# A change to a kernel

A Trainium2 kernel in raw Bass. Each change is traced through the code before it is run; then its result is given, and at the end why.

## The inputs

From the reference program:

~~~python
kernel_name = 'mk_adj_preln_d1_adj_r2_308707'
_drawn_inputs = setup_inputs
def setup_inputs(seed: int=0):
    np.random.seed(seed)
    _w = jnp.asarray
    def _rec_inputs():
        import jax
        import jax.numpy as jnp
        _gk = jax.random.key(seed)
        x = -0.0005146 + 1 * jax.random.normal(jax.random.fold_in(_gk, 1), (8, 1024, 128), jnp.float32)
        _a = jax.random.bernoulli(jax.random.fold_in(_gk, 2), 0.00195312, (8, 1024, 1024))
        _a = jnp.logical_or(_a, jnp.swapaxes(_a, -1, -2))
        _a = jnp.logical_or(_a, jnp.eye(1024, dtype=bool))
        adj = _a.astype(jnp.int32)
        return (x, adj)
    x, adj = _rec_inputs()
    def _L0_gnn_setup():
        import jax, jax.numpy as jnp
        import numpy as np
        B, N, C, OUT, S = (4, 1024, 128, 128, 25)
        DENSITY = 0.008
        key = jax.random.key(seed)
        kA, kX, kW = jax.random.split(key, 3)
        A = jax.random.bernoulli(kA, DENSITY, (B, N, N)).astype(jnp.int32)
        X = jax.random.normal(kX, (B, N, C), dtype=jnp.float32)
        W = jax.random.normal(kW, (2 * C, OUT), dtype=jnp.float32) * np.float32(1.0 / np.sqrt(2 * C))
        b = jnp.zeros((OUT,), dtype=jnp.float32)
        return {'A': A, 'X': X, 'W': W, 'b': b}
    _L0_gnn_all = _L0_gnn_setup()
    _L0_gnn_in = {k: v for k, v in _L0_gnn_all.items() if k in ('W', 'b')}
    del _L0_gnn_all
    return {'x': x, 'adj': adj, 'L0_gnn_W': _L0_gnn_in['W'], 'L0_gnn_b': _L0_gnn_in['b']}
def setup_inputs(seed=0):
    import zlib
    import numpy as np
    out = dict(_drawn_inputs(seed))
    spreads = {'L0_gnn_b': (0.0, 0.1)}
    factors = {}
    for name, (base, spread) in spreads.items():
        noise = np.random.default_rng([zlib.crc32(name.encode()), seed]).standard_normal(out[name].shape)
        drawn = base * np.exp(spread * noise) if base else spread * noise
        out[name] = jnp.asarray(drawn.astype(out[name].dtype))
    for name, factor in factors.items():
        out[name] = (out[name] * factor).astype(out[name].dtype)
    return out
~~~

## The kernel

This version passes the check below. Lines that stand in the diff are not repeated here, as marked.

~~~python
import concourse.bass as bass
from concourse import mybir
from contextlib import ExitStack
F32 = mybir.dt.float32
BF16 = mybir.dt.bfloat16
I32 = mybir.dt.int32
ALU = mybir.AluOpType
ACT = mybir.ActivationFunctionType
AX = mybir.AxisListType
P = 128
EPS = 1e-5
KEEP = 25
STATIC = 4
PAIR = 2
MARK = 128.0
CUT = -4096.0
SEL = 4
PARTS = 3
def gnn_layer(nc, x, adj, w, b, out):
    B, N, C = x.shape
    NQ = N // P
    NT = 4
    GN = NT * P
    HQ = NQ // 2
    G = B * N // GN
    NP = STATIC // PAIR
    XB = 8
    adj_g = adj.rearrange("b (g t p) m -> p (b g) t m", t=NT, p=P)
    x_g = x.rearrange("b (g t p) c -> p (b g) t c", t=NT, p=P)
    out_g = out.rearrange("b (g t p) c -> p (b g) t c", t=NT, p=P)
    ctx = ExitStack()
    with ctx:
        def sb(name, shape, dt):
            return ctx.enter_context(nc.sbuf_tensor(name, shape, dt))
        def pb(name, shape, dt):
            return ctx.enter_context(nc.psum_tensor(name, shape, dt))
        def sem(name):
            return ctx.enter_context(nc.semaphore(name))
        adj_i = sb("adj_i", [P, 2, NT, N], I32)
        adj_a = sb("adj_a", [P, 2, NT, N], BF16)
        maskT = sb("maskT", [P, 2, NQ, GN], BF16)
        rank = sb("rank", [P, 2, NQ, GN], BF16)
        pick = sb("pick", [P, 2, STATIC, HQ, GN], BF16)
        pick_more = sb("pick_more", [P, SEL, GN], BF16)
        xs = sb("xs", [P, XB, NT, C], F32)
        h32 = sb("h32", [P, 2, NT, C], F32)
        hpart = sb("hpart", [P, 2, NQ, PARTS, C], BF16)
        hrest = sb("hrest", [P, NT, C], F32)
        hT = sb("hT", [P, 2, GN], F32)
        acc = sb("acc", [P, 2, NP, PAIR, GN], F32)
        agg = sb("agg", [P, 2, GN], F32)
        y = sb("y", [P, 2, NT, C], F32)
        stats = sb("stats", [P, NT, 6], F32)
        mv = sb("mv", [P, NT, 2], F32)
        std = sb("std", [P, NT], F32)
        rstd = sb("rstd", [P, NT], F32)
        nmr = sb("nmr", [P, NT], F32)
        eps_t = sb("eps_t", [P, 1], F32)
        w_t = sb("w_t", [P, 2, C], F32)
        b_t = sb("b_t", [1, C], F32)
        b_rest = sb("b_rest", [1, C], F32)
        b_row = sb("b_row", [1, PARTS, C], BF16)
        b_parts = sb("b_parts", [PARTS, C], BF16)
        id_b = sb("id_b", [P, P], BF16)
        id_f = sb("id_f", [P, P], F32)
# ... lines 66 to 82 stand in the diff
        flip = pb("flip", [P, GN], BF16)
        prefix = pb("prefix", [P, GN], F32)
        misc = pb("misc", [P, GN], F32)
        flip_odd = got[1][:, 0, :].bitcast(BF16)[:, 0:GN]
        prefix_odd = got[1][:, 1, :]
        adj_in = [sem("adj_in0"), sem("adj_in1")]
        adj_first = [sem(f"adj_first{t}") for t in range(NT)]
        x_first = sem("x_first")
        x_in = sem("x_in")
        w_in = sem("w_in")
        b_in = sem("b_in")
        zeroed = sem("zeroed")
# ... lines 95 to 101 stand in the diff
        prefix_done = sem("prefix_done")
        rank_done = sem("rank_done")
        rank_dve = sem("rank_dve")
        pick_done = sem("pick_done")
        got_done = sem("got_done")
        started = sem("started")
        max_done = sem("max_done")
        off_done = sem("off_done")
        sel_done = sem("sel_done")
        more_got = sem("more_got")
# ... lines 112 to 118 stand in the diff
        key_step = sem("key_step")
        more_done = sem("more_done")
        cut_prefix = sem("cut_prefix")
        cut_mask = sem("cut_mask")
        hT_psum = sem("hT_psum")
        hT_done = sem("hT_done")
        fin_done = sem("fin_done")
        y_done = sem("y_done")
        out_st = [sem("out_st0"), sem("out_st1")]
        ln = sem("ln")
        std_done = sem("std_done")
        h_done = sem("h_done")
        split_act = sem("split_act")
# ... lines 132 to 139 stand in the diff
                eng.wait_ge(s, v)
# ... lines 141 to 150 stand in the diff
            else:
                eng.wait_ge(max_done, NP * ((NQ - 1) * k + q - 1) + n + 1)
        def wait_apart(eng, s, v):
            eng.wait_ge(s, v)
            eng.sem_inc(passed, 1)
        def further_items(eng, par, item):
            active = eng.value_load(more[0:1, par, ACTIVE:ACTIVE + 1], min_val=0, max_val=NQ)
            with eng.If(active):
                with eng.Fori(0, active) as t:
                    key = eng.value_load(more[0:1, par, bass.ds(t, 1)], min_val=0, max_val=NQ * (P - STATIC) + NQ - 1)
                    with eng.Fori(0, key // NQ) as level:
                        item(key % NQ, level)
                eng.nop()
# ... lines 164 to 171 stand in the diff
                wait(sp, y_done, g - XB + 1)
                sp.dma_start(xs[:, g % XB, :, :], x_g[:, g, :, :]).then_inc(x_in, 16)
            sp.dma_start(xs[:, 0, :, :], x_g[:, 0, :, :]).then_inc(x_first, 16)
            for t in range(NT):
                sp.dma_start(adj_i[:, 0, t, :], adj_g[:, 0, t, :]).then_inc(adj_first[t], 16)
            sp.dma_start(xs[:, 1:4, :, :], x_g[:, 1:4, :, :]).then_inc(x_in, 16)
            load_adj(1)
            sp.dma_start(w_t[:, :, :], w.rearrange("(two p) o -> p two o", p=P)).then_inc(w_in, 16)
# ... lines 180 to 185 stand in the diff
            for k in range(G):
# ... lines 187 to 192 stand in the diff
                sp.wait_ge(out_st[par], 8 * G)
# ... lines 194 to 210 stand in the diff
            g_.memset(ones_b[:], 1.0).then_inc(consts, 1)
            g_.memset(eps_t[:], EPS).then_inc(consts, 1)
            g_.memset(one_t[:], 1.0).then_inc(consts, 1)
            g_.iota(level_neg[:], pattern=[[-1, P]], base=-int(MARK), channel_multiplier=0,
                    allow_small_or_imprecise_dtypes=True).then_inc(consts, 1)
            g_.iota(chunk_f[:], pattern=[[1, NQ]], base=0, channel_multiplier=0,
                    allow_small_or_imprecise_dtypes=True).then_inc(consts, 1)
            def part_of(g, n):
                return hpart[:, (g // 2) % 2, HQ * (g % 2):HQ * (g % 2 + 1), n, :]
            def rest_of_h(g):
                pool.wait_ge(split_act, 2 * g + 1)
                wait(pool, split_pool, 2 * g)
                g_.tensor_tensor(hrest[:], h32[:, g % 2, :, :], part_of(g, 0), ALU.subtract).then_inc(split_pool, 1)
            def third_part(g):
# ... lines 225 to 246 stand in the diff
            g_.tensor_tensor(b_rest[:], b_t[:], b_row[0:1, 0, :], ALU.subtract).then_inc(b_split, 1)
            pool.wait_ge(b_split, 2)
            g_.tensor_copy(b_row[0:1, 1, :], b_rest[:]).then_inc(b_split, 1)
            pool.wait_ge(b_split, 3)
            g_.tensor_tensor(b_t[:], b_rest[:], b_row[0:1, 1, :], ALU.subtract).then_inc(b_split, 1)
            pool.wait_ge(b_split, 4)
            g_.tensor_copy(b_row[0:1, 2, :], b_t[:]).then_inc(b_split, 1)
            for k in range(G):
# ... lines 255 to 271 stand in the diff
                nc.scalar.activation(maskT[:, g % 2, q, :], flip[:], ACT.Sign).then_inc(mask_done, counted)
            def ranks(g, q, counted=1):
                act.wait_ge(prefix_done, NQ * g + q + 1)
                wait(act, pick_done, STATIC * 2 * (g - 1))
                wait(act, agg_done, g - 1)
                nc.scalar.copy(rank[:, g % 2, q, :], prefix[:]).then_inc(rank_done, counted)
            def deviation(g):
                act.wait_ge(ln, LN_OPS * g + 2 * NT)
                nc.scalar.activation(std[:], mv[:, :, 1], ACT.Sqrt, bias=eps_t[:, 0:1]).then_inc(std_done, 1)
            def normalise(g, tiles=range(NT)):
                act.wait_ge(ln, LN_OPS * (g + 1))
                wait(act, hT_psum, g - 1)
                for t in tiles:
                    nc.scalar.activation(h32[:, g % 2, t, :], xs[:, g % XB, t, :], ACT.Relu,
                                         bias=nmr[:, t:t + 1], scale=rstd[:, t:t + 1]).then_inc(h_done, 1)
            def part_of(g, n):
                return hpart[:, (g // 2) % 2, HQ * (g % 2):HQ * (g % 2 + 1), n, :]
            def first_part(g):
                act.wait_ge(h_done, NT * (g + 1))
                wait(act, agg_done, g - 2)
                nc.scalar.copy(part_of(g, 0), h32[:, g % 2, :, :]).then_inc(split_act, 1)
            def second_part(g):
                act.wait_ge(split_pool, 2 * g + 1)
                nc.scalar.copy(part_of(g, 1), hrest[:]).then_inc(split_act, 1)
            def start_maxima(k, n):
                act.wait_ge(got_done, NP * NQ * k + n + 1)
                wait(act, agg_done, k - 1)
                nc.scalar.copy(acc[:, k % 2, n, :, :], got[n][:]).then_inc(started, 1)
            def turned_h(g):
                act.wait_ge(hT_psum, g + 1)
                wait(act, fin_done, g - 1)
                nc.scalar.copy(hT[:, g % 2, :], misc[:]).then_inc(hT_done, 1)
# ... lines 304 to 310 stand in the diff
                act.wait_ge(rank_dve, HQ)
                def item(chunk, level):
                    s = act.snap(sel, min_val=0, max_val=G * NQ * P)
                    wait_apart(act, sel_done, s + 1)
                    wait_apart(act, more_got, s + 1)
                    nc.scalar.activation(off_by[:, bass.ds(s % 2, 1), :], rank[:, g % 2, bass.ds(chunk, 1), :], ACT.Abs,
                                         bias=level_neg[:, bass.ds(level + STATIC, 1)]).then_inc(off_done, 1)
                    wait_apart(act, off_done, s + 1)
                    nc.scalar.activation(pick_more[:, bass.ds(s % SEL, 1), :], off_by[:, bass.ds(s % 2, 1), :], ACT.Relu,
                                         bias=one_t[:, 0:1], scale=-1.0).then_inc(sel_done, 1)
                    act.reg_add(sel, sel, 1)
                further_items(act, g % 2, item)
            sel = act.alloc_register("act_sel")
            act.reg_mov(sel, 0)
            act.sem_inc(sel_done, 2)
            act.wait_ge(consts, CONSTS)
            deviation(0)
            normalise(0)
            first_part(0)
            for t in range(NT):
                absolute(0, t)
            second_part(0)
# ... lines 333 to 341 stand in the diff
                ranks(0, q, counted=2)
                mask(1, q, counted=2)
                if q == 2:
                    second_part(1)
            for t in range(NT):
                absolute(2, t)
            for k in range(G):
                for q in range(NQ):
                    if q >= HQ and k + 1 < G:
                        ranks(k + 1, 2 * q - NQ)
                    if k + 2 < G:
                        mask(k + 2, q)
                    if q == 0:
                        for n in range(NP):
                            start_maxima(k, n)
# ... lines 357 to 362 stand in the diff
                    if q == 3:
                        turned_h(k)
                    if q < NT and k + 3 < G:
# ... lines 366 to 373 stand in the diff
                        if q >= NQ - 2:
                            first = 2 * (q - (NQ - 2))
                            normalise(k + 2, range(first, first + 2))
        @block.tensor
        def _(pe):
            pe.sem_inc(more_got, SEL)
            further = pe.alloc_register("pe_further")
            pe.reg_mov(further, 0)
# ... lines 382 to 388 stand in the diff
                elif q % 2 == 0:
                    wait(pe, mask_done, NQ * g + q)
                else:
                    wait(pe, mask_dve, HQ * g + q // 2)
                    bank = flip_odd
                for t in range(NT):
                    last = nc.tensor.transpose(bank[:, t * P:(t + 1) * P], adj_a[:, g % 2, t, q * P:(q + 1) * P], id_b[:])
                last.then_inc(flip_done, 1)
            def number(g, q):
                wait_masks(pe, g)
                bank = prefix
                if g > 0 or q % 2 == 0:
                    wait(pe, rank_done, NQ * g + q)
                else:
# ... lines 403 to 425 stand in the diff
                            pe.wait_ge(cut_mask, done + n)
                        for before in range(q):
                            nc.tensor.matmul(prefix[:], ones_b[:], maskT[:, g % 2, before, :], start=(before == 0), stop=False)
                        nc.tensor.matmul(prefix[:], tri_cut[:], maskT[:, g % 2, q, :], start=(q == 0), stop=True).then_inc(cut_prefix, 1)
                    pe.wait_ge(cut_mask, done + NQ)
                    pe.reg_add(cuts, cuts, NQ)
                pe.nop()
            def gather(k, q, n):
                if q % HQ == 0 and n == 0:
                    pe.wait_ge(split_pool, 2 * (k - k % 2 + q // HQ + 1))
                if q > 0:
                    wait_taken(pe, k, q - 1, n)
                elif k > 0:
                    wait_taken(pe, k - 1, NQ - 1, n)
                for i in range(PAIR):
                    j = PAIR * n + i
                    if q % HQ == 0:
                        pe.wait_ge(pick_done, STATIC * (2 * k + q // HQ) + j + 1)
                    for part in range(PARTS):
                        last = nc.tensor.matmul(got[n][:, i, :], hpart[:, (k // 2) % 2, q, part, :], pick[:, q // HQ, j, q % HQ, :],
                                                start=(part == 0), stop=(part == PARTS - 1))
                last.then_inc(got_done, 1)
            def gather_more(k):
                pe.wait_ge(split_pool, 2 * (k - k % 2 + 2))
                def item(chunk, level):
                    d = pe.snap(further, min_val=0, max_val=G * NQ * P)
                    pe.wait_ge(sel_done, d + 3)
                    pe.wait_ge(more_max, d + 1)
                    for part in range(PARTS):
                        last = nc.tensor.matmul(got_more[:], hpart[:, (k // 2) % 2, bass.ds(chunk, 1), part, :].rearrange("p o c -> p (o c)"),
                                                pick_more[:, bass.ds(d % SEL, 1), :], start=(part == 0), stop=(part == PARTS - 1))
                    last.then_inc(more_got, 1)
                    pe.reg_add(further, further, 1)
                further_items(pe, k % 2, item)
# ... lines 460 to 473 stand in the diff
                nc.tensor.matmul(misc[:].rearrange("p (t c) -> p t c", t=NT), ones_b[0:PARTS, :],
                                 b_parts[:].unsqueeze(1).to_broadcast([PARTS, NT, C]), start=True, stop=False)
                for t in range(NT):
                    o = misc[:, t * P:(t + 1) * P]
                    nc.tensor.matmul(o, hT[:, g % 2, t * P:(t + 1) * P], w_t[:, 0, :], start=False, stop=False)
# ... lines 479 to 495 stand in the diff
                if q + 1 < NQ:
                    number(0, q + 1)
                transpose(1, q)
            for k in range(G):
                for q in range(NQ):
                    if q >= HQ and k + 1 < G:
                        number(k + 1, 2 * q - NQ)
                    if k + 2 < G and k + q > 0:
                        transpose(k + 2, q)
                    gather(k, q, 0)
                    if q >= HQ and k + 1 < G:
                        number(k + 1, 2 * q - NQ + 1)
                    if k + q == 0:
                        pe.wait_ge(mask_dve, 2 * HQ)
                        pe.wait_ge(rank_dve, HQ)
# ... lines 511 to 522 stand in the diff
                        turn_h(k)
                        if k + 1 < G:
                            cut(k + 1)
            finish(G - 1)
        @block.vector
        def _(dve):
            v = nc.vector
            dve.sem_inc(more_max, 1)
            further = dve.alloc_register("dve_further")
            dve.reg_mov(further, 0)
            cuts = dve.alloc_register("dve_cuts")
            dve.reg_mov(cuts, 0)
            def moments_of_tiles(g):
                if g == 0:
                    dve.wait_ge(x_first, 16)
                else:
                    dve.wait_ge(x_in, 16 * (max(g, 3) - 2))
                for t in range(NT):
                    v.bn_stats(stats[:, t, :], xs[:, g % XB, t, :]).then_inc(ln, 1)
            def moments(g):
                wait(dve, std_done, g)
                for t in range(NT):
                    dve.wait_ge(ln, LN_OPS * g + t + 1)
                    v.bn_aggr(mv[:, t, :], stats[:, t, :]).then_inc(ln, 1)
            def scale_bias(g):
                dve.wait_ge(std_done, g + 1)
                wait(dve, h_done, NT * g)
                v.reciprocal(rstd[:], std[:]).then_inc(ln, 1)
                dve.wait_ge(ln, LN_OPS * g + 2 * NT + 1)
                v.scalar_tensor_tensor(nmr[:], mv[:, :, 0], -1.0, rstd[:], ALU.mult, ALU.mult).then_inc(ln, 1)
            def picks(g, half, levels):
                dve.wait_ge(rank_done, NQ * g + HQ * (half + 1))
                dve.wait_ge(rank_dve, HQ // 2 * (half + 1) if g == 0 else HQ)
                wait(dve, got_done, NP * (NQ * (g - 1) + HQ * (half + 1)))
# ... lines 557 to 565 stand in the diff
                    v.reduce_sum(more[0:1, g % 2, ACTIVE:ACTIVE + 1], some[:], AX.X)
                with nc.allow_low_precision(reason="a sum of NQ whole numbers up to P"):
# ... lines 568 to 575 stand in the diff
                        v.tensor_scalar(maskT[:, g % 2, q, :], prefix[:], CUT + KEEP - 1, None, ALU.is_le).then_inc(cut_mask, 1)
                    dve.reg_add(cuts, cuts, NQ)
                dve.nop()
            def maxima(k, q):
                for n in range(NP):
                    dve.wait_ge(got_done, NP * (NQ * k + q) + n + 1)
                    wait_taken(dve, k, q - 1, n)
                    v.tensor_tensor(acc[:, k % 2, n, :, :], acc[:, k % 2, n, :, :], got[n][:], ALU.max).then_inc(max_done, 1)
            def maxima_more(k, q):
                wait_taken(dve, k, q, NP - 1)
                total = dve.value_load(more[0:1, k % 2, TOTAL:TOTAL + 1], min_val=0, max_val=NQ * P)
                with dve.If(total):
                    with dve.Fori(0, total) as _:
                        d = dve.snap(further, min_val=0, max_val=G * NQ * P)
                        dve.wait_ge(more_got, d + 1 + SEL)
                        dve.wait_ge(more_max, d + 1)
                        v.tensor_tensor(acc[:, k % 2, 0, 0, :], acc[:, k % 2, 0, 0, :], got_more[:], ALU.max).then_inc(more_max, 1)
                        dve.reg_add(further, further, 1)
                    dve.nop()
                dve.wait_ge(more_max, dve.snap(further, min_val=0, max_val=G * NQ * P) + 1)
            def join(k):
                a = acc[:, k % 2]
                wait_taken(dve, k, NQ - 1, NP - 1)
                v.tensor_tensor(a[:, 0], a[:, 0], a[:, 1], ALU.max).then_inc(joined, 1)
                dve.wait_ge(joined, k + 1)
                v.tensor_tensor(agg[:, k % 2, :], a[:, 0, 0], a[:, 0, 1], ALU.max).then_inc(agg_done, 1)
            def output(g):
                dve.wait_ge(fin_done, g + 1)
                wait(dve, out_st[g % 2], 16 * (g // 2))
                v.scalar_tensor_tensor(y[:, g % 2, :, :], misc[:].rearrange("p (t c) -> p t c", t=NT), 0.0,
                                       xs[:, g % XB, :, :], ALU.max, ALU.add).then_inc(y_done, 1)
            def odd_mask(g, q):
                dve.wait_ge(flip_done, NQ * g + q + 1)
                v.tensor_scalar(maskT[:, g % 2, q, :], flip_odd, 0.0, None, ALU.is_gt).then_inc(mask_dve, 1)
            def odd_ranks(q):
                dve.wait_ge(prefix_done, q + 1)
                v.tensor_copy(rank[:, 0, q, :], prefix_odd).then_inc(rank_dve, 1)
            moments_of_tiles(0)
            moments(0)
# ... lines 615 to 628 stand in the diff
                odd_mask(1, q)
                if q == 3:
                    picks(0, 0, [0])
# ... lines 632 to 647 stand in the diff
                        cut(k + 1)
                    if q == 3 and k + 2 < G:
                        moments_of_tiles(k + 2)
                    if q == 4 and k + 2 < G:
                        moments(k + 2)
                    if q == 5 and k + 2 < G:
                        scale_bias(k + 2)
                    if q > HQ and k + 1 < G:
                        picks(k + 1, 0, {5: [0], 6: [1, 2], 7: [3]}[q])
                join(k)
            output(G - 1)
_INS = ['x', 'adj', 'L0_gnn_W', 'L0_gnn_b']
_OUTS = [((8, 1024, 128), 'float32')]
def kernel(**inputs):
    import numpy as _np
    import concourse.bacc as _bacc
    from concourse import mybir as _mybir
    from concourse.bass_utils import run_bass_kernel_spmd as _run
    nc = _bacc.Bacc("TRN2", target_bir_lowering=False, num_devices=1)
    arrays, args = {}, []
    for name in _INS:
        a = _np.ascontiguousarray(inputs[name])
        arrays[f"in_{name}_dram"] = a
        args.append(nc.dram_tensor(f"in_{name}_dram", a.shape, _mybir.dt.from_np(a.dtype), kind="ExternalInput").ap())
    for i, (shape, dtype) in enumerate(_OUTS):
        dt = _mybir.dt.from_np(_np.dtype(dtype))
        args.append(nc.dram_tensor(f"out_{i}_dram", shape, dt, kind="ExternalOutput").ap())
    gnn_layer(nc, *args)
    r = _run(nc, [arrays], core_ids=[0])
    got = tuple(r.results[0][f"out_{i}_dram"] for i in range(len(_OUTS)))
    return got[0]
~~~

## The check

Each version is built for the chip and then run in the instruction-level simulator with its race detector on. The run must end, and the outputs must be finite and agree with the reference within bounds. A version can fail by a data race, a semaphore race, a deadlock, NaN or inf, wrong values, a read of memory that it has not written, or a refusal by the build. The simulator fills memory that was never written with NaN and refuses most reads of bytes that still belong to an earlier tile.

## Change 1, to the kernel above

~~~diff
--- before.py
+++ after.py
@@ -66,17 +66,23 @@
         tri_rank = sb("tri_rank", [P, P], BF16)
         tri_cut = sb("tri_cut", [P, P], BF16)
         ones_b = sb("ones_b", [P, P], BF16)
-        count_w = sb("count_w", [P, NQ, NQ + 1], BF16)
         level_neg = sb("level_neg", [P, P], F32)
         one_t = sb("one_t", [P, 1], F32)
         off_by = sb("off_by", [P, 2, GN], BF16)
         chunk_f = sb("chunk_f", [1, NQ], F32)
-        most = sb("most", [NQ + 1, 1], F32)
-        counts = sb("counts", [1, NQ + 1], F32)
+        degree = sb("degree", [P, 4, NT], F32)
+        degree_most = sb("degree_most", [P, 1], F32)
+        degree_max = sb("degree_max", [1, 1], F32)
+        long_i = sb("long_i", [1, 2], I32)
+        last_row = sb("last_row", [NQ, GN], BF16)
+        above = sb("above", [NQ, GN], BF16)
+        in_chunk = sb("in_chunk", [NQ, GN], BF16)
+        most = sb("most", [NQ, 1], F32)
+        counts = sb("counts", [1, NQ], F32)
         extra = sb("extra", [1, NQ], F32)
         some = sb("some", [1, NQ], F32)
         keys = sb("keys", [1, NQ], F32)
-        KEYS, ACTIVE, LONG, TOTAL = 0, NQ, NQ + 1, NQ + 2
+        KEYS, ACTIVE, TOTAL = 0, NQ, NQ + 1
         more = sb("more", [1, 2, 16], I32)
         got = [pb(f"got{n}", [P, PAIR, GN], F32) for n in range(NP)]
         got_more = pb("got_more", [P, GN], F32)
@@ -95,7 +101,6 @@
         consts = sem("consts")
         b_split = sem("b_split")
         abs_done = sem("abs_done")
-        abs_dve = sem("abs_dve")
         flip_done = sem("flip_done")
         mask_done = sem("mask_done")
         mask_dve = sem("mask_dve")
@@ -112,7 +117,12 @@
         more_max = sem("more_max")
         joined = sem("joined")
         agg_done = sem("agg_done")
-        count_done = sem("count_done")
+        tile_most = sem("tile_most")
+        degree_row = sem("degree_row")
+        degree_read = sem("degree_read")
+        long_done = sem("long_done")
+        rows_in = sem("rows_in")
+        counting = sem("counting")
         most_done = sem("most_done")
         most_row = sem("most_row")
         counts_done = sem("counts_done")
@@ -132,8 +142,8 @@
         split_pool = sem("split_pool")
         passed = sem("passed")
         LN_OPS = 2 * NT + 2
-        KEY_OPS = 5
-        CONSTS = 8
+        KEY_OPS = 4
+        CONSTS = 7
         block = ctx.enter_context(nc.Block())
         def wait(eng, s, v):
             if v > 0:
@@ -141,10 +151,6 @@
         def wait_masks(eng, g):
             eng.wait_ge(mask_done, NQ * (g + 1))
             eng.wait_ge(mask_dve, HQ * min(g + 1, 2))
-        def wait_abs(eng, g):
-            eng.wait_ge(abs_done, NT * (g + 1))
-            if g > 0:
-                eng.wait_ge(abs_dve, NT // 2)
         def wait_taken(eng, k, q, n):
             if q == 0:
                 eng.wait_ge(started, NP * k + n + 1)
@@ -164,8 +170,7 @@
         @block.sync
         def _(sp):
             def load_adj(g):
-                if g >= 2:
-                    wait_abs(sp, g - 2)
+                wait(sp, abs_done, NT * (g - 1))
                 sp.dma_start(adj_i[:, g % 2, :, :], adj_g[:, g, :, :]).then_inc(adj_in[g % 2], 16)
             def load_x(g):
                 sp.wait_ge(x_in, 16 * (g - 3))
@@ -180,6 +185,12 @@
             sp.dma_start(b_t[0:1, :], b.rearrange("(one o) -> one o", one=1)).then_inc(w_in, 16)
             for g in (2, 3):
                 load_adj(g)
+            def load_rows(g):
+                sp.wait_ge(rank_done, NQ * (g + 1))
+                sp.wait_ge(rank_dve, HQ)
+                wait(sp, most_done, g)
+                sp.dma_start(last_row[:], rank[P - 1:P, g % 2, :, :]).then_inc(rows_in, 16)
+            load_rows(0)
             sp.wait_ge(b_split, 5)
             for n in range(PARTS):
                 sp.dma_start(b_parts[n:n + 1, :], b_row[0:1, n, :]).then_inc(b_in, 16)
@@ -187,6 +198,8 @@
                 if k + 4 < G:
                     load_adj(k + 4)
                     load_x(k + 4)
+                if k + 1 < G:
+                    load_rows(k + 1)
                 sp.wait_ge(y_done, k + 1)
                 sp.dma_start(out_g[:, k, :, :], y[:, k % 2, :, :]).then_inc(out_st[k % 2], 16)
             for par in (0, 1):
@@ -194,17 +207,13 @@
         @block.gpsimd
         def _(pool):
             g_ = nc.gpsimd
-            for t in (id_b, tri_rank, tri_cut, id_f, count_w):
+            for t in (id_b, tri_rank, tri_cut, id_f):
                 g_.memset(t[:], 0.0).then_inc(zeroed, 1)
-            pool.wait_ge(zeroed, 5)
+            pool.wait_ge(zeroed, 4)
             for t, v in ((id_b, 1.0), (tri_rank, MARK), (tri_cut, CUT), (id_f, 1.0)):
                 g_.affine_select(out=t[:], in_=t[:], compare_op=ALU.not_equal, fill=v, base=0,
                                  pattern=[[-1, P]], channel_multiplier=1).then_inc(zeroed, 1)
-            for q in range(NQ):
-                g_.memset(count_w[:, q, q:q + 1], 1.0)
-                last = g_.memset(count_w[:, q, NQ:NQ + 1], 1.0)
-            last.then_inc(consts, 1)
-            pool.wait_ge(zeroed, 9)
+            pool.wait_ge(zeroed, 8)
             for t in (tri_rank, tri_cut):
                 g_.affine_select(out=t[:], in_=t[:], compare_op=ALU.is_ge, fill=1.0, base=0,
                                  pattern=[[-1, P]], channel_multiplier=1).then_inc(consts, 1)
@@ -225,22 +234,18 @@
                 pool.wait_ge(split_act, 2 * g + 2)
                 g_.tensor_tensor(part_of(g, 2), hrest[:], part_of(g, 1), ALU.subtract).then_inc(split_pool, 1)
             def make_keys(g):
-                m = more[0:1, g % 2, :]
                 pool.wait_ge(counts_done, g + 1)
                 wait(pool, agg_done, g - 1)
                 g_.tensor_scalar(extra[:], counts[:, 0:NQ], float(-STATIC), 0.0, ALU.add, ALU.max).then_inc(key_step, 1)
-                g_.tensor_scalar(m[:, LONG:LONG + 1], counts[:, NQ:NQ + 1], float(-KEEP), 0.0, ALU.add, ALU.max).then_inc(key_step, 1)
                 pool.wait_ge(key_step, KEY_OPS * g + 1)
                 g_.tensor_scalar(some[:], extra[:], 1.0, None, ALU.min).then_inc(key_step, 1)
                 wait(pool, more_done, g)
                 g_.tensor_scalar(keys[:], extra[:], float(NQ), None, ALU.mult).then_inc(key_step, 1)
-                pool.wait_ge(key_step, KEY_OPS * g + 4)
+                pool.wait_ge(key_step, KEY_OPS * g + 3)
                 g_.tensor_tensor(keys[:], keys[:], chunk_f[:], ALU.add).then_inc(key_step, 1)
             for g in (0, 1):
                 rest_of_h(g)
                 third_part(g)
-                if g == 0:
-                    make_keys(0)
             pool.wait_ge(w_in, 32)
             g_.tensor_copy(b_row[0:1, 0, :], b_t[:]).then_inc(b_split, 1)
             pool.wait_ge(b_split, 1)
@@ -255,17 +260,18 @@
                 if 0 < k < G - 1:
                     rest_of_h(k + 1)
                     third_part(k + 1)
-                if k + 1 < G:
-                    make_keys(k + 1)
+                make_keys(k)
         @block.scalar
         def _(act):
-            def absolute(g, t, counted=1):
+            def absolute(g, t):
                 if g == 0:
                     act.wait_ge(adj_first[t], 16)
                 else:
                     act.wait_ge(adj_in[g % 2], 16 * ((g + 1) // 2))
                 wait(act, flip_done, NQ * (g - 1))
-                nc.scalar.activation(adj_a[:, g % 2, t, :], adj_i[:, g % 2, t, :], ACT.Abs).then_inc(abs_done, counted)
+                wait(act, tile_most, g - 3)
+                nc.scalar.activation(adj_a[:, g % 2, t, :], adj_i[:, g % 2, t, :], ACT.Abs,
+                                     accum_out=degree[:, g % 4, t:t + 1]).then_inc(abs_done, 1)
             def mask(g, q, counted=1):
                 act.wait_ge(flip_done, NQ * g + q + 1)
                 wait(act, prefix_done, NQ * (g - 1))
@@ -304,7 +310,7 @@
             def row_of_counts(g):
                 act.wait_ge(most_row, g + 1)
                 wait(act, key_step, KEY_OPS * g)
-                nc.scalar.copy(counts[:], misc[0:1, 0:NQ + 1]).then_inc(counts_done, 1)
+                nc.scalar.copy(counts[:], misc[0:1, 0:NQ]).then_inc(counts_done, 1)
             def select(g):
                 act.wait_ge(more_done, g + 1)
                 act.wait_ge(rank_done, NQ * (g + 1))
@@ -333,9 +339,8 @@
             for q in range(0, NQ, 2):
                 mask(0, q, counted=2)
             deviation(1)
-            row_of_counts(0)
-            for t in range(NT // 2):
-                absolute(1, t, counted=2)
+            for t in range(NT):
+                absolute(1, t)
             normalise(1)
             first_part(1)
             for q in range(0, NQ, 2):
@@ -357,6 +362,8 @@
                     if q == 1:
                         if 0 < k < G - 1:
                             second_part(k + 1)
+                        row_of_counts(k)
+                    if q == 2:
                         select(k)
                     if q >= HQ and k + 1 < G:
                         ranks(k + 1, 2 * q - NQ + 1)
@@ -366,8 +373,6 @@
                         absolute(k + 3, q)
                     if q == 0 and 0 < k < G - 1:
                         first_part(k + 1)
-                    if q == 1 and k + 1 < G:
-                        row_of_counts(k + 1)
                     if k + 2 < G:
                         if q == 5:
                             deviation(k + 2)
@@ -382,7 +387,7 @@
             cuts = pe.alloc_register("pe_cuts")
             pe.reg_mov(cuts, 0)
             def transpose(g, q):
-                wait_abs(pe, g)
+                pe.wait_ge(abs_done, NT * (g + 1))
                 bank = flip
                 if g >= 2:
                     pe.wait_ge(mask_done, NQ * g + q)
@@ -403,23 +408,20 @@
                     wait(pe, rank_dve, q // 2)
                     bank = prefix_odd
                 nc.tensor.matmul(bank[:], tri_rank[:], maskT[:, g % 2, q, :], start=True, stop=True).then_inc(prefix_done, 1)
-            def count_chunk(g, q):
-                return nc.tensor.matmul(misc[0:NQ + 1, :], count_w[:, q, :], maskT[:, g % 2, q, :],
-                                        start=(q == 0), stop=(q == NQ - 1))
-            def count(g):
-                wait_masks(pe, g)
+            def row_of_degrees(g):
+                pe.wait_ge(tile_most, g + 1)
                 wait(pe, hT_done, g - 1)
-                for q in range(NQ):
-                    last = count_chunk(g, q)
-                last.then_inc(count_done, 1)
+                nc.tensor.matmul(misc[0:1, 0:P], degree_most[:, 0:1], id_f[:], start=True, stop=True).then_inc(degree_row, 1)
             def count_row(g):
                 pe.wait_ge(most_done, g + 1)
-                nc.tensor.matmul(misc[0:1, 0:NQ + 1], most[:, 0:1], id_f[0:NQ + 1, 0:NQ + 1],
+                pe.wait_ge(degree_read, min(g + 2, G))
+                wait(pe, hT_done, g)
+                nc.tensor.matmul(misc[0:1, 0:NQ], most[:, 0:1], id_f[0:NQ, 0:NQ],
                                  start=True, stop=True).then_inc(most_row, 1)
             def cut(g):
-                pe.wait_ge(more_done, g + 1)
+                pe.wait_ge(long_done, g + 1)
                 wait(pe, rank_done, NQ * g)
-                with pe.If(pe.value_load(more[0:1, g % 2, LONG:LONG + 1], min_val=0, max_val=N)):
+                with pe.If(pe.value_load(long_i[0:1, g % 2:g % 2 + 1], min_val=0, max_val=1)):
                     done = pe.snap(cuts, min_val=0, max_val=NQ * G)
                     for n, q in enumerate(range(NQ - 1, -1, -1)):
                         if n:
@@ -460,14 +462,14 @@
             def turn_h(g):
                 pe.wait_ge(h_done, NT * (g + 1))
                 wait(pe, y_done, g)
-                pe.wait_ge(counts_done, min(g + 2, G))
+                pe.wait_ge(counts_done, g + 1)
                 for t in range(NT):
                     last = nc.tensor.transpose(misc[:, t * P:(t + 1) * P], h32[:, g % 2, t, :], id_f[:])
                 last.then_inc(hT_psum, 1)
             def finish(g):
                 pe.wait_ge(agg_done, g + 1)
                 pe.wait_ge(hT_done, min(g + 1, G))
-                pe.wait_ge(counts_done, min(g + 3, G) if g + 1 < G else G)
+                pe.wait_ge(counts_done, min(g + 2, G))
                 if g == 0:
                     pe.wait_ge(w_in, 32)
                     pe.wait_ge(b_in, 16 * PARTS)
@@ -479,17 +481,10 @@
                     last = nc.tensor.matmul(o, agg[:, g % 2, t * P:(t + 1) * P], w_t[:, 1, :], start=False, stop=(t == NT - 1))
                 last.then_inc(fin_done, 1)
             pe.wait_ge(consts, CONSTS)
-            transpose(0, 0)
             for q in range(NQ):
-                if q + 1 < NQ:
-                    transpose(0, q + 1)
-                if q % 2 == 0:
-                    pe.wait_ge(mask_done, q + 2)
-                else:
-                    pe.wait_ge(mask_dve, q // 2 + 1)
-                last = count_chunk(0, q)
-            last.then_inc(count_done, 1)
-            count_row(0)
+                transpose(0, q)
+                if q == 2:
+                    row_of_degrees(0)
             cut(0)
             number(0, 0)
             for q in range(NQ):
@@ -511,12 +506,12 @@
                     gather(k, q, 1)
                     if k + q == 0:
                         transpose(2, 0)
-                    if q == 2:
+                    if q == 3:
                         gather_more(k)
                     if q == 0 and k + 1 < G:
-                        count(k + 1)
-                    if q == 1 and k + 1 < G:
-                        count_row(k + 1)
+                        row_of_degrees(k + 1)
+                    if q == 1:
+                        count_row(k)
                     if q == 2 and k > 0:
                         finish(k - 1)
                     if q == 3:
@@ -557,9 +552,23 @@
                 for j in levels:
                     v.tensor_scalar(pick[:, half, j, :, :], rank[:, g % 2, HQ * half:HQ * (half + 1), :], MARK + j, None,
                                     ALU.is_equal).then_inc(pick_done, 1)
-            def most_of(g):
-                dve.wait_ge(count_done, g + 1)
-                v.reduce_max(most[:, 0:1], misc[0:NQ + 1, :], AX.X).then_inc(most_done, 1)
+            def most_degree(g):
+                dve.wait_ge(abs_done, NT * (g + 1))
+                wait(dve, degree_row, g)
+                v.reduce_max(degree_most[:], degree[:, g % 4, :], AX.X).then_inc(tile_most, 1)
+            def is_long(g):
+                dve.wait_ge(degree_row, g + 1)
+                v.reduce_max(degree_max[:], misc[0:1, 0:P], AX.X).then_inc(degree_read, 1)
+                dve.wait_ge(degree_read, g + 1)
+                v.tensor_scalar(long_i[0:1, g % 2:g % 2 + 1], degree_max[:], float(KEEP), None, ALU.is_gt).then_inc(long_done, 1)
+            def count_chunks(g):
+                dve.wait_ge(rows_in, 16 * (g + 1))
+                v.tensor_scalar(above[:], last_row[:], MARK, 1.0 - MARK, ALU.is_ge, ALU.mult).then_inc(counting, 1)
+                dve.wait_ge(counting, 2 * g + 1)
+                v.tensor_tensor(in_chunk[:], last_row[:], above[:], ALU.add).then_inc(counting, 1)
+                dve.wait_ge(counting, 2 * g + 2)
+                wait(dve, most_row, g)
+                v.reduce_max(most[:, 0:1], in_chunk[:], AX.X).then_inc(most_done, 1)
             def sort_keys(g):
                 dve.wait_ge(key_step, KEY_OPS * (g + 1))
                 with nc.allow_low_precision(reason="a sum of NQ values 0 or 1"):
@@ -568,8 +577,8 @@
                     v.reduce_sum(more[0:1, g % 2, TOTAL:TOTAL + 1], extra[:], AX.X)
                 v.max(more[0:1, g % 2, KEYS:KEYS + NQ], keys[:]).then_inc(more_done, 1)
             def cut(g):
-                dve.wait_ge(more_done, g + 1)
-                with dve.If(dve.value_load(more[0:1, g % 2, LONG:LONG + 1], min_val=0, max_val=N)):
+                dve.wait_ge(long_done, g + 1)
+                with dve.If(dve.value_load(long_i[0:1, g % 2:g % 2 + 1], min_val=0, max_val=1)):
                     done = dve.snap(cuts, min_val=0, max_val=NQ * G)
                     for n, q in enumerate(range(NQ - 1, -1, -1)):
                         dve.wait_ge(cut_prefix, done + n + 1)
@@ -615,14 +624,13 @@
             scale_bias(0)
             for q in range(1, NQ, 2):
                 odd_mask(0, q)
+                if q == 1:
+                    most_degree(0)
+                if q == 3:
+                    is_long(0)
             moments_of_tiles(1)
             moments(1)
-            most_of(0)
-            sort_keys(0)
             scale_bias(1)
-            dve.wait_ge(adj_in[1], 16)
-            for t in range(NT // 2, NT):
-                v.tensor_scalar(adj_a[:, 1, t, :], adj_i[:, 1, t, :], 0.0, None, ALU.not_equal).then_inc(abs_dve, 1)
             cut(0)
             for q in range(1, NQ, 2):
                 odd_ranks(q)
@@ -632,16 +640,20 @@
             picks(0, 0, range(1, STATIC))
             for k in range(G):
                 for q in range(NQ):
+                    if q == 1 and k + 1 < G:
+                        is_long(k + 1)
                     if q > 0:
                         maxima(k, q)
+                    if q == 0 and k + 1 < G:
+                        most_degree(k + 1)
+                    if q == 3:
+                        maxima_more(k, q)
+                    if q < HQ:
+                        picks(k, 1, {0: [0, 1], 1: [], 2: [2], 3: [3]}[q])
+                    if q == 0:
+                        count_chunks(k)
                     if q == 2:
-                        maxima_more(k, q)
-                    if q == 0 and k + 1 < G:
-                        most_of(k + 1)
-                    if 0 < q < HQ:
-                        picks(k, 1, {1: [0, 1], 2: [2], 3: [3]}[q])
-                    if q == 2 and k + 1 < G:
-                        sort_keys(k + 1)
+                        sort_keys(k)
                     if q == 2 and k > 0:
                         output(k - 1)
                     if q == 3 and k + 1 < G:
~~~

### Trace

1. Hunks in order.
 - Buffers: `count_w` goes. `degree`, `degree_most`, `degree_max`, `long_i`, `last_row`, `above` and `in_chunk` arrive. `most` and `counts` shrink to NQ, and LONG leaves `more`.
 - Semaphores: `abs_dve` and `count_done` go. `tile_most`, `degree_row`, `degree_read`, `long_done`, `rows_in` and `counting` arrive. KEY_OPS becomes 4 and CONSTS 7.
 - SP: `load_adj` waits on `abs_done` alone. New `load_rows` moves partition 127 of `rank` into `last_row`.
 - Pool: four memsets, and `make_keys(k)` now runs inside iteration k.
 - ACT: `absolute` gains `accum_out`. `row_of_counts(k)` is at q 1 and `select(k)` at q 2.
 - PE: `count` becomes `row_of_degrees`. `cut` waits on `long_done`, `count_row(k)` is at q 1, and `gather_more(k)` is at q 3.
 - DVE: `most_degree`, `is_long` and `count_chunks` are new. `sort_keys(k)` moves to q 2 of iteration k and `maxima_more` to q 3.

2. Constants. With `count_w` gone, `zeroed` reaches 4 after the memsets and 8 after the selects. CONSTS loses one increment, from 8 to 7. `make_keys` increments four times: extra, some, product, sum. The wait at +1 guards `extra`, and the wait at +3 covers both `some` and the product. G = 8*1024/512 = 16. The counts agree.

3. `degree` slots. `absolute(g)` writes slot g%4 behind `wait(act, tile_most, g - 3)`. For g=4 that is 1, so `most_degree(0)` has read slot 0. `most_degree(g)` waits `abs_done` 4*(g+1), which covers all four tiles, and group 1 is now entirely ACT's. The Trainium skill's ScalarE activation-table page gives the accumulator output as the fp32 sum along the free dimension, so `degree` is the row degree. The diagonal plus about four neighbours keeps it far below 25, so `cut` is normally not entered.

4. The `misc` bank. PE order in iteration k is degrees(k+1), `count_row(k)`, `finish(k-1)`, `turn_h(k)`.
 - Degrees wait `hT_done` k.
 - `count_row` waits `degree_read` k+2, which is `is_long(k+1)`'s read.
 - `finish(k-1)` waits `counts_done` k+1.
 - `turn_h(k)` waits `y_done` k.
 At start-up, degrees(1) waits `tile_most` 2, which DVE raises only after passing `dve.wait_ge(degree_read, 1)`. At k=15, `degree_read` 16 is reachable. No two owners of the bank overlap.

5. `last_row` and `rank`. `load_rows(g)` waits all 8*(g+1) counts of `rank_done`, `rank_dve` 4, and `most_done` g, so the last readers of `last_row` have finished. `ranks(g+2)` rewrites the slot after `agg_done` g+1. `join(g)` sits on DVE behind the `rows_in` wait, so the DMA read is over by then. Source view [1, NQ, GN] against destination [NQ, GN] has equal element counts. The Trainium skill does not say whether the builder objects to the unequal ranks.

6. Progress. At start-up PE stops at q 2 for `tile_most` 1, and DVE gives it after `odd_mask(0, 1)`, which needs only flips 0 and 1. SP passes `load_adj(3)` at `abs_done` 8, then `load_rows(0)`. In iteration k the chain is `count_chunks` (DVE q 0), `count_row` (PE q 1), `row_of_counts` (ACT q 1), `make_keys` (Pool), `sort_keys` (DVE q 2), `select` (ACT q 2). Pool's `third_part(k + 1)` needs `second_part(k + 1)`, which ACT issues before `row_of_counts(k)`. No cycle appears.

7. `more`: who writes, who reads, and with which wait? DVE writes `more[0:1, g % 2, ...]` in `sort_keys`, ending with `.then_inc(more_done, 1)`. Readers are `further_items` on ACT and PE, and `maxima_more` on DVE. ACT's `select` begins with `act.wait_ge(more_done, g + 1)`, so ACT is ordered.

8. DVE's own read. `maxima_more(k, 3)` waits `wait_taken(dve, k, 3, 1)`, a `max_done` from `maxima(k, 3)`, issued after `sort_keys(k)` on the same engine. VectorE's queue is strict FIFO and that wait is on the later operation's completion, so the earlier reductions are finished too.

9. PE's read. `gather_more(k)` starts with `pe.wait_ge(split_pool, 2 * (k - k % 2 + 2))` and goes straight to `further_items`, whose first line is `eng.value_load(more[0:1, par, ACTIVE:ACTIVE + 1], ...)`. Neither function waits on `more_done`. Before the change, PE's `cut(g)` supplied it with `pe.wait_ge(more_done, g + 1)`, for `cut(0)` at start-up and `cut(k+1)` one iteration ahead. That line is now `pe.wait_ge(long_done, g + 1)`, and `long_done` comes from `is_long`, long before `sort_keys`.

10. Does another wait order it? For k=0, PE before `gather_more(0)` at q 3 meets the following.
 - `transpose(2, 3)` waits `mask_done` 19. ACT issues `mask(2, 2)` before `select(0)`.
 - `gather(0, 3, 0)` and `gather(0, 3, 1)` wait `max_done` of `maxima(0, 2)`. DVE runs that before `picks(0, 1, [2])` and `sort_keys(0)`.
 - `split_pool` 4 comes from start-up.
 - `count_row(0)` waits are all upstream of the keys.
 For k=1, `finish(0)` adds `counts_done` 2, also upstream of `sort_keys(1)`. `turn_h`'s `y_done` wait, which would follow `sort_keys`, comes after `gather_more` and asks only for y_done k. That is raised by `output(k-1)`, but too late for this load. No printed wait orders the load.

11. Timing for k=0. After `maxima(0, 2)`, DVE still has a 2048-element pick, two reductions and the `max`. PE only issues six matmuls before its sequencer takes the load. The load can thus precede the first write to slot 0 and see unwritten bytes. For k≥2 it can see group k-2's keys. The first key load is equally unordered against `v.max`.

12. Remaining spots. `cut(0)` on PE has lost the mask wait that counting gave, but that matters only when the branch is taken, which these degrees exclude. `long_i`'s slot reuse is ordered through `degree_row`, which PE issues after its earlier `cut`. `extra` is rewritten after `counts_done`, behind the previous `select`'s `more_done` wait. These hold.

13. Weighing. The unordered PE load of `more` against DVE's `sort_keys` exists in every iteration, whatever the data. The race detector should name it as two accesses to SBUF that nothing orders. A read of unwritten bytes at k=0 is the nearest alternative symptom of the same fault. The forecast is a data race.

Verdict before the run: it fails with a data race (chance of passing: 6 in 100).

### Result

The version read memory that it had not written, or went out of bounds.

~~~text
RuntimeError: Attempt to read data for sbuf tensor more (id: 52) accessed memory that's uninitialized
~~~

## Trying a fix

Step 9 found it: the message names `more`, whose slot 0 the load in `gather_more(0)` reads before `sort_keys(0)`. The repair gives `gather_more` the lost `more_done` wait, and `cut` the mask waits lost with `count`, as step 12 noted.

~~~diff
--- before.py
+++ after.py
@@ -421,4 +421,5 @@
             def cut(g):
                 pe.wait_ge(long_done, g + 1)
+                wait_masks(pe, g)
                 wait(pe, rank_done, NQ * g)
                 with pe.If(pe.value_load(long_i[0:1, g % 2:g % 2 + 1], min_val=0, max_val=1)):
@@ -450,4 +451,5 @@
             def gather_more(k):
                 pe.wait_ge(split_pool, 2 * (k - k % 2 + 2))
+                pe.wait_ge(more_done, k + 1)
                 def item(chunk, level):
                     d = pe.snap(further, min_val=0, max_val=G * NQ * P)
~~~

`more_done` k+1 follows all three writes of group k, so every PE load of that slot is ordered. `sort_keys(k)` needs PE only up to its gathers at q 2, so the wait at q 3 closes no cycle. `number(0, 0)` already asks for the same masks as `cut(0)`, and later groups have theirs. The remaining risk is a second fault in the new degree or row path, which the early stop hid. Chance of passing: 85 in 100.

The patched version passed the check.

The run confirms that PE's wait for `more_done` ends the early read, without one in `maxima_more`; the patched version was not run on a chip. The patch cures the fault and gives up only PE's freedom to enter `gather_more` before the keys are sorted. No run tested alone the added `wait_masks(pe, g)`. `number(0, 0)` asked for the same masks just after `cut(0)`, so it matters only where that branch is taken.

## Why change 1 failed

The check refuses a `value_load` of SBUF bytes that nothing has written. Before the change, both `cut` functions began with a wait for `more_done` at `g + 1`, so PE and DVE had passed it before using the keys.

A chip would be harmed (not run): the Trainium skill's architecture page says engines run in parallel and only semaphores order them, so PE could loop on a stale count.

The trace in hindsight. Steps 9 to 11 reach the cause; the error is in step 13, "The race detector should name it as two accesses to SBUF that nothing orders." It put the unordered pair first, though step 11 had already said that the load can precede the first write "and see unwritten bytes". That a race report would come ahead of the read check was assumed. On the first trip slot 0 of `more` has no earlier writer, so an early load there finds only uninitialised bytes.

Step 8 stands: it rests on a semaphore raised when a later DVE operation completes, not on queue order alone, so the hazard of a same-engine read after a write with no semaphore between does not arise. The awaited count is 14k+6, the second `maxima(k, 3)` operation.

To carry over. When a change swaps the semaphore an earlier function waits on, look for later readers on that engine which relied on the old wait; if the first trip's load can run before the buffer's only writer, expect an uninitialised read ahead of a race report.
